# A change to a kernel

A Trainium2 kernel in raw Bass. Each change is traced through the code before it is run; then its result is given, and at the end why.

## The kernel

This version passes the check below. Parts that the changes do not touch are left out, as marked.

~~~python
import concourse.bass as bass
from concourse import mybir
from contextlib import ExitStack
F32 = mybir.dt.float32
I32 = mybir.dt.int32
ALU = mybir.AluOpType
ACT = mybir.ActivationFunctionType
AX = mybir.AxisListType
def later(n, least):
    return not isinstance(n, int) or n >= least
def gnn_program(nc, x, src, dst, edge_type, W1, b1, W2, b2, eps, Wrel, rel_bias, Wloop, out):
    N, D = x.shape
    E, = src.shape
    R = Wrel.shape[0]
    P = 128
    C = D // P
    KT = 8
    GE = KT * P
    NG = -(-E // GE)
    TAIL = E - (NG - 1) * GE
    TAIL_P = TAIL // KT
    NB = 2
    GB = NG // NB
    SLOTS = 4
    ROUNDS = NG // SLOTS
    W = P
    NT = -(-N // P)
    LAST = (NT - 1) * P
    LEFT = N - LAST
    SPLIT = LEFT // 16 * 16
    EARLY = NT - 3
    ACC = N + W
    ST = 4
    SETS = (NT - 1) // ST
    PAIRS = SETS // 2
    FREE_BANKS = 2
    NCONST = 9
    PLAN = 6
    MSG_BANK = (5, 6, 7, 5)
    NOWHERE = 1 << 14
    HALF = 0.5 ** 0.5
    LN_EPS = 1e-5
    NCH = R * D // 512
    RC = 512 // D
    assert NG == NB * GB and NG == SLOTS * ROUNDS and TAIL % KT == 0 and (NT - 1) % (2 * ST) == 0
    assert NOWHERE > N + W and NCH == 4 and C == 2
    h0_rows = nc.dram_tensor("h0_rows", (N, D), F32, kind="Internal").ap()
    msg_rows = nc.dram_tensor("msg_rows", (N, R * D), F32, kind="Internal").ap()
    msg_table = msg_rows.rearrange("n (r d) -> (n r) d", r=R)
    rest_rows = nc.dram_tensor("rest_rows", (N, D), F32, kind="Internal").ap()
    with ExitStack() as ctx:
        def sb(name, shape, dt=F32):
            return ctx.enter_context(nc.sbuf_tensor(name, shape, dt))
        def sem(name):
            return ctx.enter_context(nc.semaphore(name))
        sums = sb("sums", [P, C, ACC])
        rows = sb("rows", [P, SLOTS, KT, D])
        onehot = sb("onehot", [P, 2, KT, W])
        idx_all = sb("idx_all", [P, 2, NG, KT], I32)
        idx = sb("idx", [P, SLOTS, KT], I32)
        ready = sb("ready", [1, NG])
# ... lines 62 to 68 left out
        dst_all = sb("dst_all", [P, NG, KT])
# ... lines 70 to 81 left out
        w1 = sb("w1", [P, C, D])
        w2 = sb("w2", [P, C, D])
        wrel = sb("wrel", [P, C, R, D])
        wloop = sb("wloop", [P, C, D])
        b1_c = sb("b1_c", [P, C])
        b2_r = sb("b2_r", [P, D])
        bias_r = sb("bias_r", [P, D])
        eps1 = sb("eps1", [P, 1])
        lneps = sb("lneps", [P, 1])
        xin = sb("xin", [P, 2, ST, D])
        h_out = sb("h_out", [P, 2, ST, D])
        stats = sb("stats", [P, 2, ST, 6])
        meanvar = sb("meanvar", [P, 2, ST, 2])
        std = sb("std", [P, 2, ST])
        rstd = sb("rstd", [P, 2, ST])
        shift = sb("shift", [P, 2, ST])
# ... lines 98 to 100 left out
        msg = sb("msg", [P, R * D])
        turned = sb("turned", [P, C, P])
        x_in = sb("x_in", [P, D])
        x_b2 = sb("x_b2", [P, D])
        x1_bias = sb("x1_bias", [P, D])
        rest = sb("rest", [P, D])
        h1 = sb("h1", [P, D])
        out_sb = sb("out_sb", [P, D])
        room = [rows[:, n].rearrange("p k (b f) -> p (k b f)", b=1) for n in range(SLOTS)]
        def as_blocks(ap):
            return ap.rearrange("p (b e) -> p b e", b=NB)
        src_raw, type_raw, dst_raw = (as_blocks(room[n].bitcast(I32)) for n in (0, 1, 2))
        src_f, type_f, to_msg_f, dst_f = (as_blocks(room[n]) for n in (3, 0, 1, 0))
        psum = ctx.enter_context(nc.psum_tensor("psum", [P, 8, 512], F32))
        bank = [psum[:, n] for n in range(8)]
        s_pad = sem("s_pad")
        s_lists = sem("s_lists")
        s_float = sem("s_float")
        s_const = sem("s_const")
        s_iota = sem("s_iota")
        s_ident = sem("s_ident")
        s_weights = sem("s_weights")
        s_eps_in = sem("s_eps_in")
        s_eps = sem("s_eps")
        s_listT = sem("s_listT")
        s_listC = sem("s_listC")
# ... lines 127 to 130 left out
        s_max = sem("s_max")
        s_maxT = sem("s_maxT")
        s_flag = sem("s_flag")
        s_xin = [sem(f"s_xin{n}") for n in range(2)]
        s_stats = sem("s_stats")
        s_mv = sem("s_mv")
        s_std = sem("s_std")
        s_rstd = sem("s_rstd")
        s_shift = sem("s_shift")
        s_h0 = sem("s_h0")
        s_h0t = sem("s_h0t")
        s_self = sem("s_self")
        s_h0st = [sem(f"s_h0st{n}") for n in range(2)]
        s_free = [sem(f"s_free{n}") for n in range(SLOTS)]
        s_idx = [sem(f"s_idx{n}") for n in range(SLOTS)]
# ... lines 146 to 152 left out
        s_x = sem("s_x")
# ... lines 154 to 172 left out
        s_msgst = sem("s_msgst")
        s_restst = sem("s_restst")
        s_rin = sem("s_rin")
# ... lines 176 to 178 left out
        s_outst = sem("s_outst")
        s_pass = {e: sem(f"s_pass_{e}") for e in ("pool", "act", "dve")}
        set_rows = "(t p) d -> p t d"
        block = ctx.enter_context(nc.Block())
        def set_of(rows_ap, n):
            return rows_ap[bass.ds(n * ST * P, ST * P), :].rearrange(set_rows, p=P)
        @block.sync
        def _(sp):
            for n in range(2):
                sp.dma_start(xin[:, n], set_of(x, n)).then_inc(s_xin[n], 16)
            for to, of in ((eps1[:], eps.partition_broadcast(P)), (b2_r[:], b2.partition_broadcast(P)),
                           (bias_r[:], rel_bias.partition_broadcast(P)),
                           (w1[:], W1.rearrange("(k p) d -> p k d", p=P)),
                           (w2[:], W2.rearrange("(k p) d -> p k d", p=P)),
                           (wloop[:], Wloop.rearrange("(k p) d -> p k d", p=P)),
                           (wrel[:, 0], Wrel[:, 0:P].rearrange("r p d -> p r d")),
                           (wrel[:, 1], Wrel[:, P:D].rearrange("r p d -> p r d"))):
                sp.dma_start(to, of).then_inc(s_weights, 16)
            sp.dma_start(b1_c[:], b1.rearrange("(o p) -> p o", p=P), allow_slow_non_contiguous=True
                         ).then_inc(s_weights, 16)
            sp.wait_ge(s_pad, 1)
            for raw, flat in ((src_raw, src), (type_raw, edge_type), (dst_raw, dst)):
                g = 0
                for b, m in ((0, GB), (1, GB - 2), (1, 1)):
                    p0 = g - GB * b
                    sp.dma_start(raw[p0:p0 + m, b, :],
                                 flat[g * GE:(g + m) * GE].rearrange("(g e) -> g e", e=GE)).then_inc(s_lists, 16)
                    g += m
                sp.dma_start(raw[GB - 1:GB, 1, 0:TAIL],
                             flat[(NG - 1) * GE:E].rearrange("(g e) -> g e", g=1)).then_inc(s_lists, 16)
            def h0_set(i, n, s, tiles, then):
                sp.wait_ge(s_h0, n + 1)
                if tiles == ST:
                    sp.dma_start(set_of(h0_rows, n), h_out[:, s]).then_inc(s_h0st[s], 16)
                else:
                    for a, z in ((0, SPLIT), (SPLIT, LEFT)):
                        sp.dma_start(h0_rows[LAST + a:LAST + z, :], h_out[a:z, s, 0]).then_inc(s_h0st[s], 16)
                if then == ST:
                    sp.dma_start(xin[:, s], set_of(x, n + 2)).then_inc(s_xin[s], 16)
                elif then:
                    sp.dma_start(xin[0:LEFT, s, 0], x[LAST:N, :]).then_inc(s_xin[s], 16)
            with sp.Fori(0, PAIRS - 1) as i:
                for s in range(2):
                    h0_set(i, 2 * i + s, s, ST, ST)
            h0_set(PAIRS - 1, SETS - 2, 0, ST, 1)
            h0_set(PAIRS - 1, SETS - 1, 1, ST, 0)
            h0_set(PAIRS, SETS, 0, 1, 0)
            def feed(layer):
                with sp.Fori(0, ROUNDS) as i:
                    for b in range(SLOTS):
                        sp.wait_ge(s_free[b], i + (layer * ROUNDS + 1))
                        sp.dma_start(idx[:, b], idx_all[:, layer, bass.ds(SLOTS * i + b, 1), :].rearrange(
                            "p g k -> p (g k)")).then_inc(s_idx[b], 16)
            sp.wait_ge(s_listC, 4)
            feed(0)
            sp.wait_ge(s_listC, 8)
            feed(1)
        @block.gpsimd
        def _(pool):
            nc.gpsimd.iota(iota_i[:], pattern=[[1, W]], base=0, channel_multiplier=0)
            nc.gpsimd.iota(part_i[:], pattern=[[0, 1]], base=0, channel_multiplier=1).then_inc(s_const, 1)
            nc.gpsimd.memset(src_raw, 0)
            nc.gpsimd.memset(type_raw, 0)
            nc.gpsimd.memset(dst_raw, NOWHERE).then_inc(s_pad, 1)
            pool.wait_ge(s_lists, 16 * 12)
            nc.gpsimd.tensor_copy(src_f, src_raw).then_inc(s_float, 1)
            pool.wait_ge(s_float, 1)
            nc.gpsimd.tensor_copy(type_f, type_raw).then_inc(s_float, 1)
            pool.wait_ge(s_float, 2)
            nc.gpsimd.tensor_scalar(to_msg_f, src_f, float(R), None, ALU.mult).then_inc(s_float, 1)
            pool.wait_ge(s_float, 3)
            nc.gpsimd.tensor_tensor(to_msg_f, to_msg_f, type_f, ALU.add).then_inc(s_float, 1)
            pool.wait_ge(s_float, 4)
            nc.gpsimd.tensor_copy(dst_f, dst_raw).then_inc(s_float, 1)
            def gather(layer, table):
                with pool.Fori(0, ROUNDS) as i:
                    for b in range(SLOTS):
                        pool.wait_ge(s_idx[b], 16 * i + 16 * (layer * ROUNDS + 1))
                        pool.sem_inc(s_pass["pool"], 1)
                        for k in range(KT):
                            pool.indirect_dma_start(
                                out=rows[:, b, k], out_offset=None, in_=table,
                                in_offset=bass.IndirectOffsetOnAxis(ap=idx[:, b, k:k + 1], axis=0),
                            ).then_inc(s_rows[b], 16)
            pool.wait_ge(s_h0st[0], 16 * (PAIRS + 2))
            pool.wait_ge(s_h0st[1], 16 * PAIRS)
            pool.wait_ge(s_listT, 12)
            gather(0, h0_rows)
            pool.wait_ge(s_msgst, 16 * (NT + 1))
            gather(1, msg_table)
        @block.scalar
        def _(act):
            def h0_set(i, n, s, tiles):
                act.wait_ge(s_mv, n + 1)
                nc.scalar.activation(std[:, s, 0:tiles], meanvar[:, s, 0:tiles, 1], ACT.Sqrt,
                                     bias=lneps[:]).then_inc(s_std, 1)
                act.wait_ge(s_shift, n + 1)
                if later(n, 2):
                    act.wait_ge(s_h0t, n - 1)
                    act.wait_ge(s_h0st[s], 16 * i)
                for t in range(tiles):
                    last = nc.scalar.activation(h_out[:, s, t], xin[:, s, t], ACT.Relu,
                                                bias=shift[:, s, t:t + 1], scale=rstd[:, s, t:t + 1])
                last.then_inc(s_h0, 1)
            act.wait_ge(s_iota, 1)
            for s in range(2):
                h0_set(0, s, s, ST)
            with act.Fori(1, PAIRS) as i:
                for s in range(2):
                    h0_set(i, 2 * i + s, s, ST)
            h0_set(PAIRS, SETS, 0, 1)
            for n in range(3 * NB * 2):
                a, b, h = n // (NB * 2), n // 2 % NB, n % 2
                act.wait_ge(s_listT, n + 1)
                to = idx_all[:, a] if a < 2 else dst_all[:]
                nc.scalar.copy(to[:, b * GB:(b + 1) * GB, 4 * h:4 * h + 4].rearrange("p g k -> p k g"),
                               bank[4 + n % 4][:, 0:4 * GB].rearrange("p (k g) -> p k g", k=4)
                               ).then_inc(s_listC, 1)
            act.wait_ge(s_weights, 16 * NCONST)
            act.wait_ge(s_plan, PLAN)
            early = act.value_load(tile_i[0:1, NG:NG + 1], min_val=0, max_val=EARLY)
            act.dma_start(x_in[:], x[0:P, :]).then_inc(s_x, 16)
            def load(to, rows_ap, j, count):
                if isinstance(j, int) and j == NT - 1:
                    act.dma_start(to[0:LEFT], rows_ap[LAST:N, :]).then_inc(count, 16)
                elif not isinstance(j, int) or j < NT:
                    act.dma_start(to[:], rows_ap[bass.ds(j * P, P), :]).then_inc(count, 16)
            def store(rows_ap, j, of, count):
                if isinstance(j, int) and j == NT - 1:
                    for a, z in ((0, SPLIT), (SPLIT, LEFT)):
                        act.dma_start(rows_ap[LAST + a:LAST + z, :], of[a:z]).then_inc(count, 16)
                else:
                    act.dma_start(rows_ap[bass.ds(j * P, P), :], of[:]).then_inc(count, 16)
            def messages(j, n):
                act.wait_ge(s_msg[n], j + 1)
                nc.scalar.copy(msg[:, 512 * n:512 * (n + 1)], bank[MSG_BANK[n]]).then_inc(s_msgc[n], 1)
            def dense(j, g, done):
                act.wait_ge(s_y1, j + 1)
# ... lines 317 to 319 left out
                last.then_inc(s_hid, 1)
                nc.scalar.copy(sums[:, :, bass.ds(j * P, P)], zeros[:]).then_inc(s_zero, 1)
                act.wait_ge(s_mv3, j + 1)
                nc.scalar.activation(std[:, 0, 0:1], meanvar[:, 0, 0, 1:2], ACT.Sqrt,
                                     bias=lneps[:]).then_inc(s_std3, 1)
                act.wait_ge(s_xb, j + 1)
                load(x_in, x, j + 1, s_x)
                act.wait_ge(s_shift3, j + 1)
                nc.scalar.activation(h1[:], x1[:], ACT.Relu, bias=shift[:, 0, 0:1], scale=rstd[:, 0, 0:1]
                                     ).then_inc(s_h1, 1)
                act.wait_ge(s_h1tp, j + 1)
                nc.scalar.copy(h1t[:], bank[4][:, 0:C * P].rearrange("p (c n) -> p c n", c=C)
                               ).then_inc(s_h1t, 1)
                act.wait_ge(s_msgst, 16 * j)
                messages(j, 0)
                messages(j, 2)
                for n in range(NCH):
                    act.wait_ge(s_msgc[n], j + 1)
                store(msg_rows, j, msg, s_msgst)
                act.wait_ge(s_rest, j + 1)
                store(rest_rows, j, rest, s_restst)
            def finish(j, g, done):
                if g is not None:
                    act.wait_ge(s_added, g + (done + FREE_BANKS))
                act.sem_inc(s_pass["act"], 1)
                nc.scalar.copy(turned[:], sums[:, :, bass.ds(j * P, P)]).then_inc(s_fin, 1)
                act.wait_ge(s_out, j + 1)
                store(out, j, out_sb, s_outst)
                load(rest, rest_rows, j + 1, s_rin)
            def tiles(layer, work):
                with act.Fori(0, ROUNDS) as i:
                    for b in range(SLOTS):
                        g = SLOTS * i + b
                        turn = act.value_load(turn_i[0:1, bass.ds(g, 1)], min_val=0, max_val=1)
                        with act.If(turn == 1):
                            j = act.value_load(tile_i[0:1, bass.ds(g, 1)], min_val=0, max_val=EARLY)
                            work(j, g, layer * NG)
                act.wait_ge(s_sums, layer + 1)
                with act.Fori(early, NT - 2) as j:
                    work(j, None, 0)
                for j in (NT - 2, NT - 1):
                    work(j, None, 0)
            tiles(0, dense)
            act.wait_ge(s_restst, 16 * (NT + 1))
            load(rest, rest_rows, 0, s_rin)
            tiles(1, finish)
            act.wait_ge(s_outst, 16 * (NT + 1))
        @block.vector
        def _(dve):
            def stage_in(i, n, s, tiles):
                dve.wait_ge(s_xin[s], 16 * (i + 1))
                for t in range(tiles):
                    last = nc.vector.bn_stats(stats[:, s, t], xin[:, s, t])
                last.then_inc(s_stats, 1)
                dve.wait_ge(s_stats, n + 1)
                dve.sem_inc(s_pass["dve"], 1)
                for t in range(tiles):
                    last = nc.vector.bn_aggr(meanvar[:, s, t], stats[:, s, t])
                last.then_inc(s_mv, 1)
            def stage_norm(n, s, tiles):
                dve.wait_ge(s_std, n + 1)
                nc.vector.reciprocal(rstd[:, s, 0:tiles], std[:, s, 0:tiles]).then_inc(s_rstd, 1)
                dve.wait_ge(s_rstd, n + 1)
                nc.vector.scalar_tensor_tensor(out=shift[:, s, 0:tiles], in0=meanvar[:, s, 0:tiles, 0],
                                               scalar=-1.0, in1=rstd[:, s, 0:tiles],
                                               op0=ALU.mult, op1=ALU.mult).then_inc(s_shift, 1)
            def stage_self(n, s, tiles):
                at = n * (ST * P) if tiles == ST else LAST
                dve.wait_ge(s_h0t, n + 1)
                for c in range(C):
                    last = nc.vector.tensor_scalar(sums[:, c, bass.ds(at, tiles * P)],
                                                   bank[2 * s + c][:, 0:tiles * P], eps1[:], None, ALU.mult)
                last.then_inc(s_self, 1)
            nc.vector.memset(lneps[:], LN_EPS)
            nc.vector.memset(first[:], 0.0)
            nc.vector.memset(zeros[:], 0.0)
# ... lines 396 to 400 left out
            nc.vector.tensor_copy(iota_w[:], iota_i[:])
            nc.vector.tensor_copy(part_f[:], part_i[:]).then_inc(s_iota, 1)
            dve.wait_ge(s_iota, 2)
            nc.vector.memset(first[0:1, :], 1.0)
            nc.vector.tensor_scalar(ident[:], iota_w[:], part_f[:], None, ALU.is_equal).then_inc(s_ident, 1)
            dve.wait_ge(s_weights, 16 * NCONST)
            nc.vector.tensor_scalar_add(eps1[:], eps1[:], 1.0).then_inc(s_eps, 1)
            dve.wait_ge(s_eps, 1)
            stage_in(0, 0, 0, ST)
            stage_norm(0, 0, ST)
            stage_in(0, 1, 1, ST)
            stage_self(0, 0, ST)
            stage_norm(1, 1, ST)
            with dve.Fori(1, PAIRS) as i:
                for s in range(2):
                    stage_in(i, 2 * i + s, s, ST)
                    stage_self(2 * i + s - 1, 1 - s, ST)
                    stage_norm(2 * i + s, s, ST)
            stage_in(PAIRS, SETS, 0, 1)
            stage_self(SETS - 1, 1, ST)
            stage_norm(SETS, 0, 1)
            stage_self(SETS, 0, 1)
            dve.wait_ge(s_base, 1)
            nc.vector.tensor_copy(base_f[:], bank[0][:, 0:NG])
            nc.vector.tensor_copy(base_i[:], bank[0][:, 0:NG]).then_inc(s_base_c, 1)
            dve.wait_ge(s_base_c, 1)
            nc.vector.tensor_tensor(local[:, 0:NG], dst_all[:], base_f[:].unsqueeze(2).broadcast_to([P, NG, KT]),
                                    ALU.subtract).then_inc(s_local, 1)
            dve.wait_ge(s_local, 1)
            mid = onehot[:, 0:2].rearrange("p q k w -> p (q k w)")[:, 0:NG * KT].rearrange("p (g k) -> p g k", k=KT)
            nc.vector.tensor_scalar(mid, local[:, 0:NG], -(W - 1) / 2, None, ALU.add).then_inc(s_viol, 1)
            dve.wait_ge(s_viol, 1)
            nc.vector.tensor_reduce(check[:, 0:1], mid[:, 0:NG - 1], axis=AX.XY, op=ALU.max,
# ... lines 434 to 469 left out
            def one_hots(q, nodes, dests):
                return nc.vector.tensor_tensor(
                    onehot[:, q], nodes.unsqueeze(1).broadcast_to([P, KT, W]),
                    dests.rearrange("p g k -> p (g k)").unsqueeze(2).broadcast_to([P, KT, W]), ALU.is_equal)
            def add(q, at):
                cols = sums[:, :, bass.ds(at, W)]
                return nc.vector.tensor_tensor(cols, cols, psum[:, 2 * q:2 * q + C, 0:W], ALU.add)
            early = dve.value_load(tile_i[0:1, NG:NG + 1], min_val=0, max_val=EARLY)
            def accumulate(layer, before, after):
# ... lines 479 to 497 left out
                with dve.Else():
                    done = layer * NG * NT
                    with dve.Fori(0, ROUNDS) as i:
                        for b in range(SLOTS):
# ... lines 502 to 514 left out
                            dve.sem_inc(s_free[b], 1)
                    dve.wait_ge(s_added, done + NG * NT + FREE_BANKS)
                dve.sem_inc(s_sums, 1)
                with dve.Fori(early, NT) as j:
                    before(j)
                    after(j)
            dve.wait_ge(s_self, SETS + 1)
            dve.sem_inc(s_added, FREE_BANKS)
            def dense_before(j):
                dve.wait_ge(s_x, 16 * j + 16)
                nc.vector.tensor_tensor(x_b2[:], x_in[:], b2_r[:], ALU.add).then_inc(s_xb, 1)
                dve.wait_ge(s_xb, j + 1)
                dve.wait_ge(s_y2, j + 1)
                nc.vector.tensor_tensor(x1[:], x_b2[:], bank[4][:, C * P:C * P + D], ALU.add).then_inc(s_x1, 1)
                dve.wait_ge(s_x1, j + 1)
                nc.vector.bn_stats(stats[:, 0, 0], x1[:]).then_inc(s_stats3, 1)
                dve.wait_ge(s_stats3, j + 1)
                dve.sem_inc(s_pass["dve"], 1)
                nc.vector.bn_aggr(meanvar[:, 0, 0], stats[:, 0, 0]).then_inc(s_mv3, 1)
                dve.wait_ge(s_std3, j + 1)
                nc.vector.reciprocal(rstd[:, 0, 0:1], std[:, 0, 0:1]).then_inc(s_rstd3, 1)
                dve.wait_ge(s_rstd3, j + 1)
                nc.vector.scalar_tensor_tensor(out=shift[:, 0, 0:1], in0=meanvar[:, 0, 0, 0:1], scalar=-1.0,
                                               in1=rstd[:, 0, 0:1], op0=ALU.mult, op1=ALU.mult
                                               ).then_inc(s_shift3, 1)
                nc.vector.tensor_tensor(x1_bias[:], x1[:], bias_r[:], ALU.add).then_inc(s_x1b, 1)
            def messages(j, n):
                dve.wait_ge(s_msg[n], j + 1)
                nc.vector.tensor_copy(msg[:, 512 * n:512 * (n + 1)], bank[MSG_BANK[n]]).then_inc(s_msgc[n], 1)
            def dense_after(j):
                dve.wait_ge(s_msgst, 16 * j)
                messages(j, 1)
                dve.wait_ge(s_x1b, j + 1)
                dve.wait_ge(s_restst, 16 * j)
                dve.wait_ge(s_loop, j + 1)
                nc.vector.scalar_tensor_tensor(out=rest[:], in0=bank[4][:, C * P:C * P + D], scalar=HALF,
                                               in1=x1_bias[:], op0=ALU.mult, op1=ALU.add).then_inc(s_rest, 1)
                messages(j, 3)
            accumulate(0, dense_before, dense_after)
            def finish(j):
                dve.wait_ge(s_rin, 16 * j + 16)
                dve.wait_ge(s_outst, 16 * j)
                dve.wait_ge(s_fint, j + 1)
                nc.vector.scalar_tensor_tensor(out=out_sb[:], in0=bank[5][:, 0:D], scalar=HALF,
                                               in1=rest[:], op0=ALU.mult, op1=ALU.add).then_inc(s_out, 1)
# ... lines 560 to 562 left out
        def _(pe):
            for b in range(SLOTS):
                pe.sem_inc(s_free[b], 1)
            pe.wait_ge(s_ident, 1)
            def turn_h0(n, s, tiles):
                pe.wait_ge(s_h0, n + 1)
                if later(n, 2):
                    pe.wait_ge(s_self, n - 1)
                for t in range(tiles):
                    for c in range(C):
                        last = nc.tensor.transpose(bank[2 * s + c][:, t * P:(t + 1) * P],
                                                   h_out[:, s, t, c * P:(c + 1) * P], ident[:])
                last.then_inc(s_h0t, 1)
            for s in range(2):
                turn_h0(s, s, ST)
            with pe.Fori(1, PAIRS) as i:
                for s in range(2):
                    turn_h0(2 * i + s, s, ST)
            turn_h0(SETS, 0, 1)
            n = 0
            for flat, ready in ((src_f, 1), (to_msg_f, 4), (dst_f, 5)):
                pe.wait_ge(s_float, ready)
                for b in range(NB):
                    for h in range(2):
                        if n >= 4:
                            pe.wait_ge(s_listC, n - 3)
                        for k in range(4):
                            last = nc.tensor.transpose(bank[4 + n % 4][:, k * GB:(k + 1) * GB],
                                                       flat[0:GB, b, 4 * h + k:GE:KT], ident[0:GB, 0:GB])
                        last.then_inc(s_listT, 1)
                        n += 1
            pe.wait_ge(s_listC, n)
            pe.wait_ge(s_self, SETS + 1)
            nc.tensor.matmul(bank[0][:, 0:NG], first[:], dst_all[:, :, 0], start=True, stop=True
                             ).then_inc(s_base, 1)
            pe.wait_ge(s_max, 1)
# ... lines 599 to 602 left out
            def window_sums(b, q):
                for k in range(KT):
                    for c in range(C):
                        last = nc.tensor.matmul(bank[2 * q + c][:, 0:W], rows[:, b, k, c * P:(c + 1) * P],
                                                onehot[:, q, k], start=k == 0, stop=k == KT - 1)
                return last
            early = pe.value_load(tile_i[0:1, NG:NG + 1], min_val=0, max_val=EARLY)
            def accumulate(layer, before, after):
# ... lines 611 to 637 left out
                with pe.Fori(early, NT) as j:
                    before(j)
                    after(j)
            pe.wait_ge(s_weights, 16 * NCONST)
            def dense_before(j):
                pe.wait_ge(s_rest, j)
                for o in range(C):
                    for k in range(C):
                        last = nc.tensor.matmul(bank[4][:, o * P:(o + 1) * P], w1[:, k, o * P:(o + 1) * P],
                                                sums[:, k, bass.ds(j * P, P)], start=k == 0, stop=k == C - 1)
                last.then_inc(s_y1, 1)
                pe.wait_ge(s_hid, j + 1)
                for k in range(C):
                    last = nc.tensor.matmul(bank[4][:, C * P:C * P + D], hidden[:, k], w2[:, k],
                                            start=k == 0, stop=k == C - 1)
                last.then_inc(s_y2, 1)
            def messages(j, n):
                for k in range(C):
                    last = nc.tensor.matmul(bank[MSG_BANK[n]], h1t[:, k],
                                            wrel[:, k, RC * n:RC * (n + 1)].rearrange("p r d -> p (r d)"),
                                            start=k == 0, stop=k == C - 1)
                last.then_inc(s_msg[n], 1)
# ... lines 660 to 675 left out
            def finish(j):
                pe.wait_ge(s_fin, j + 1)
                pe.wait_ge(s_out, j)
                for c in range(C):
                    last = nc.tensor.transpose(bank[5][:, c * P:(c + 1) * P], turned[:, c], ident[:])
                last.then_inc(s_fint, 1)
            pe.wait_ge(s_msgc[3], NT)
            accumulate(1, lambda j: None, finish)
_INS = ['x', 'src', 'dst', 'edge_type_8', 'L0_gnn_W1', 'L0_gnn_b1', 'L0_gnn_W2', 'L0_gnn_b2', 'L0_gnn_eps',
        'L1_gnn_weight', 'L1_gnn_h_bias', 'L1_gnn_loop_weight']
def kernel(**inputs):
# ... lines 687 to 692 left out
    for name in _INS:
        a = _np.ascontiguousarray(inputs[name])
        arrays[f"in_{name}_dram"] = a
        args.append(nc.dram_tensor(f"in_{name}_dram", a.shape, _mybir.dt.from_np(a.dtype), kind="ExternalInput").ap())
    out = nc.dram_tensor("out_dram", inputs['x'].shape, _mybir.dt.float32, kind="ExternalOutput").ap()
# ... lines 698 to 701 left out
~~~

## The check

Each version is built for the chip and then run in the instruction-level simulator with its race detector on. The run must end, and the outputs must be finite and agree with the reference within bounds. A version can fail by a data race, a semaphore race, a deadlock, NaN or inf, wrong values, a read of memory that it has not written, or a refusal by the build. The simulator fills memory that was never written with NaN and refuses most reads of bytes that still belong to an earlier tile.

## Change 1, to the kernel above

~~~diff
--- before.py
+++ after.py
@@ -28,26 +28,28 @@
     LAST = (NT - 1) * P
     LEFT = N - LAST
     SPLIT = LEFT // 16 * 16
-    EARLY = NT - 3
+    EARLY = NT - 1
     ACC = N + W
     ST = 4
     SETS = (NT - 1) // ST
-    PAIRS = SETS // 2
+    XS = 4
+    TURNS = SETS // XS
     FREE_BANKS = 2
-    NCONST = 9
+    NCONST = 8
     PLAN = 6
     MSG_BANK = (5, 6, 7, 5)
+    PAD_P = (GB - 1) // 32 * 32
     NOWHERE = 1 << 14
     HALF = 0.5 ** 0.5
     LN_EPS = 1e-5
     NCH = R * D // 512
     RC = 512 // D
-    assert NG == NB * GB and NG == SLOTS * ROUNDS and TAIL % KT == 0 and (NT - 1) % (2 * ST) == 0
+    assert NG == NB * GB and NG == SLOTS * ROUNDS and TAIL % KT == 0 and (NT - 1) % (XS * ST) == 0
     assert NOWHERE > N + W and NCH == 4 and C == 2
     h0_rows = nc.dram_tensor("h0_rows", (N, D), F32, kind="Internal").ap()
-    msg_rows = nc.dram_tensor("msg_rows", (N, R * D), F32, kind="Internal").ap()
+    msg_rows = nc.dram_tensor("msg_rows", (NT * P, R * D), F32, kind="Internal").ap()
     msg_table = msg_rows.rearrange("n (r d) -> (n r) d", r=R)
-    rest_rows = nc.dram_tensor("rest_rows", (N, D), F32, kind="Internal").ap()
+    rest_rows = nc.dram_tensor("rest_rows", (NT * P, D), F32, kind="Internal").ap()
     with ExitStack() as ctx:
         def sb(name, shape, dt=F32):
             return ctx.enter_context(nc.sbuf_tensor(name, shape, dt))
@@ -88,7 +90,7 @@
         bias_r = sb("bias_r", [P, D])
         eps1 = sb("eps1", [P, 1])
         lneps = sb("lneps", [P, 1])
-        xin = sb("xin", [P, 2, ST, D])
+        xin = sb("xin", [P, XS, ST, D])
         h_out = sb("h_out", [P, 2, ST, D])
         stats = sb("stats", [P, 2, ST, 6])
         meanvar = sb("meanvar", [P, 2, ST, 2])
@@ -106,11 +108,12 @@
         rest = sb("rest", [P, D])
         h1 = sb("h1", [P, D])
         out_sb = sb("out_sb", [P, D])
-        room = [rows[:, n].rearrange("p k (b f) -> p (k b f)", b=1) for n in range(SLOTS)]
+        room = [wrel[:, 0], wrel[:, 1], msg[:].rearrange("p (r d) -> p r d", r=R),
+                onehot[:].rearrange("p q k w -> p (q k w)").rearrange("p (r d) -> p r d", r=R)]
         def as_blocks(ap):
-            return ap.rearrange("p (b e) -> p b e", b=NB)
-        src_raw, type_raw, dst_raw = (as_blocks(room[n].bitcast(I32)) for n in (0, 1, 2))
-        src_f, type_f, to_msg_f, dst_f = (as_blocks(room[n]) for n in (3, 0, 1, 0))
+            return ap[0:GB].rearrange("p r d -> p (r d)").rearrange("p (b e) -> p b e", b=NB)
+        raws = src_raw, type_raw, dst_raw = [as_blocks(room[n].bitcast(I32)) for n in range(3)]
+        src_f, src_scaled, to_msg_f, dst_f = (as_blocks(room[n]) for n in (3, 0, 1, 2))
         psum = ctx.enter_context(nc.psum_tensor("psum", [P, 8, 512], F32))
         bank = [psum[:, n] for n in range(8)]
         s_pad = sem("s_pad")
@@ -131,7 +134,7 @@
         s_max = sem("s_max")
         s_maxT = sem("s_maxT")
         s_flag = sem("s_flag")
-        s_xin = [sem(f"s_xin{n}") for n in range(2)]
+        s_xin = [sem(f"s_xin{n}") for n in range(XS)]
         s_stats = sem("s_stats")
         s_mv = sem("s_mv")
         s_std = sem("s_std")
@@ -139,7 +142,7 @@
         s_shift = sem("s_shift")
         s_h0 = sem("s_h0")
         s_h0t = sem("s_h0t")
-        s_self = sem("s_self")
+        s_self = [sem(f"s_self{n}") for n in range(C)]
         s_h0st = [sem(f"s_h0st{n}") for n in range(2)]
         s_free = [sem(f"s_free{n}") for n in range(SLOTS)]
         s_idx = [sem(f"s_idx{n}") for n in range(SLOTS)]
@@ -184,20 +187,11 @@
             return rows_ap[bass.ds(n * ST * P, ST * P), :].rearrange(set_rows, p=P)
         @block.sync
         def _(sp):
-            for n in range(2):
+            for n in range(XS):
                 sp.dma_start(xin[:, n], set_of(x, n)).then_inc(s_xin[n], 16)
-            for to, of in ((eps1[:], eps.partition_broadcast(P)), (b2_r[:], b2.partition_broadcast(P)),
-                           (bias_r[:], rel_bias.partition_broadcast(P)),
-                           (w1[:], W1.rearrange("(k p) d -> p k d", p=P)),
-                           (w2[:], W2.rearrange("(k p) d -> p k d", p=P)),
-                           (wloop[:], Wloop.rearrange("(k p) d -> p k d", p=P)),
-                           (wrel[:, 0], Wrel[:, 0:P].rearrange("r p d -> p r d")),
-                           (wrel[:, 1], Wrel[:, P:D].rearrange("r p d -> p r d"))):
-                sp.dma_start(to, of).then_inc(s_weights, 16)
-            sp.dma_start(b1_c[:], b1.rearrange("(o p) -> p o", p=P), allow_slow_non_contiguous=True
-                         ).then_inc(s_weights, 16)
+            sp.dma_start(eps1[:], eps.partition_broadcast(P)).then_inc(s_eps_in, 16)
             sp.wait_ge(s_pad, 1)
-            for raw, flat in ((src_raw, src), (type_raw, edge_type), (dst_raw, dst)):
+            for raw, flat in zip(raws, (src, edge_type, dst)):
                 g = 0
                 for b, m in ((0, GB), (1, GB - 2), (1, 1)):
                     p0 = g - GB * b
@@ -206,23 +200,21 @@
                     g += m
                 sp.dma_start(raw[GB - 1:GB, 1, 0:TAIL],
                              flat[(NG - 1) * GE:E].rearrange("(g e) -> g e", g=1)).then_inc(s_lists, 16)
-            def h0_set(i, n, s, tiles, then):
+            def h0_set(n, s):
                 sp.wait_ge(s_h0, n + 1)
-                if tiles == ST:
-                    sp.dma_start(set_of(h0_rows, n), h_out[:, s]).then_inc(s_h0st[s], 16)
+                if isinstance(n, int) and n == SETS:
+                    for a, z in ((0, SPLIT), (SPLIT, LEFT)):
+                        sp.dma_start(h0_rows[LAST + a:LAST + z, :], h_out[a:z, s % 2, 0]).then_inc(s_h0st[s % 2], 16)
                 else:
-                    for a, z in ((0, SPLIT), (SPLIT, LEFT)):
-                        sp.dma_start(h0_rows[LAST + a:LAST + z, :], h_out[a:z, s, 0]).then_inc(s_h0st[s], 16)
-                if then == ST:
-                    sp.dma_start(xin[:, s], set_of(x, n + 2)).then_inc(s_xin[s], 16)
-                elif then:
-                    sp.dma_start(xin[0:LEFT, s, 0], x[LAST:N, :]).then_inc(s_xin[s], 16)
-            with sp.Fori(0, PAIRS - 1) as i:
-                for s in range(2):
-                    h0_set(i, 2 * i + s, s, ST, ST)
-            h0_set(PAIRS - 1, SETS - 2, 0, ST, 1)
-            h0_set(PAIRS - 1, SETS - 1, 1, ST, 0)
-            h0_set(PAIRS, SETS, 0, 1, 0)
+                    sp.dma_start(set_of(h0_rows, n), h_out[:, s % 2]).then_inc(s_h0st[s % 2], 16)
+            with sp.Fori(0, TURNS - 1) as i:
+                for s in range(XS):
+                    h0_set(XS * i + s, s)
+                    sp.dma_start(xin[:, s], set_of(x, XS * i + s + XS)).then_inc(s_xin[s], 16)
+            h0_set(SETS - XS, 0)
+            sp.dma_start(xin[0:LEFT, 0, 0], x[LAST:N, :]).then_inc(s_xin[0], 16)
+            for s in range(1, XS + 1):
+                h0_set(SETS - XS + s, s)
             def feed(layer):
                 with sp.Fori(0, ROUNDS) as i:
                     for b in range(SLOTS):
@@ -231,25 +223,20 @@
                             "p g k -> p (g k)")).then_inc(s_idx[b], 16)
             sp.wait_ge(s_listC, 4)
             feed(0)
-            sp.wait_ge(s_listC, 8)
+            sp.wait_ge(s_listC, 12)
             feed(1)
         @block.gpsimd
         def _(pool):
             nc.gpsimd.iota(iota_i[:], pattern=[[1, W]], base=0, channel_multiplier=0)
             nc.gpsimd.iota(part_i[:], pattern=[[0, 1]], base=0, channel_multiplier=1).then_inc(s_const, 1)
-            nc.gpsimd.memset(src_raw, 0)
-            nc.gpsimd.memset(type_raw, 0)
-            nc.gpsimd.memset(dst_raw, NOWHERE).then_inc(s_pad, 1)
             pool.wait_ge(s_lists, 16 * 12)
             nc.gpsimd.tensor_copy(src_f, src_raw).then_inc(s_float, 1)
+            nc.gpsimd.tensor_copy(dst_f, dst_raw).then_inc(s_float, 1)
             pool.wait_ge(s_float, 1)
-            nc.gpsimd.tensor_copy(type_f, type_raw).then_inc(s_float, 1)
-            pool.wait_ge(s_float, 2)
-            nc.gpsimd.tensor_scalar(to_msg_f, src_f, float(R), None, ALU.mult).then_inc(s_float, 1)
-            pool.wait_ge(s_float, 3)
-            nc.gpsimd.tensor_tensor(to_msg_f, to_msg_f, type_f, ALU.add).then_inc(s_float, 1)
+            nc.gpsimd.tensor_scalar(src_scaled, src_f, float(R), None, ALU.mult).then_inc(s_float, 1)
+            nc.gpsimd.tensor_copy(to_msg_f, type_raw).then_inc(s_float, 1)
             pool.wait_ge(s_float, 4)
-            nc.gpsimd.tensor_copy(dst_f, dst_raw).then_inc(s_float, 1)
+            nc.gpsimd.tensor_tensor(to_msg_f, to_msg_f, src_scaled, ALU.add).then_inc(s_float, 1)
             def gather(layer, table):
                 with pool.Fori(0, ROUNDS) as i:
                     for b in range(SLOTS):
@@ -260,55 +247,68 @@
                                 out=rows[:, b, k], out_offset=None, in_=table,
                                 in_offset=bass.IndirectOffsetOnAxis(ap=idx[:, b, k:k + 1], axis=0),
                             ).then_inc(s_rows[b], 16)
-            pool.wait_ge(s_h0st[0], 16 * (PAIRS + 2))
-            pool.wait_ge(s_h0st[1], 16 * PAIRS)
-            pool.wait_ge(s_listT, 12)
+            pool.wait_ge(s_h0st[0], 16 * (SETS // 2 + 2))
+            pool.wait_ge(s_h0st[1], 16 * (SETS // 2))
             gather(0, h0_rows)
-            pool.wait_ge(s_msgst, 16 * (NT + 1))
+            pool.wait_ge(s_msgst, 16 * NT)
             gather(1, msg_table)
         @block.scalar
         def _(act):
-            def h0_set(i, n, s, tiles):
+            def std_set(n, s, tiles):
                 act.wait_ge(s_mv, n + 1)
-                nc.scalar.activation(std[:, s, 0:tiles], meanvar[:, s, 0:tiles, 1], ACT.Sqrt,
+                nc.scalar.activation(std[:, s % 2, 0:tiles], meanvar[:, s % 2, 0:tiles, 1], ACT.Sqrt,
                                      bias=lneps[:]).then_inc(s_std, 1)
+            def self_set(n, s, tiles):
+                act.wait_ge(s_h0t, n + 1)
+                act.sem_inc(s_pass["act"], 1)
+                nc.scalar.activation(sums[:, 1, bass.ds(n * (ST * P), tiles * P)],
+                                     bank[2 * (s % 2) + 1][:, 0:tiles * P], ACT.Copy, scale=eps1[:]
+                                     ).then_inc(s_self[1], 1)
+            def h0_set(n, s, stores, tiles):
                 act.wait_ge(s_shift, n + 1)
                 if later(n, 2):
                     act.wait_ge(s_h0t, n - 1)
-                    act.wait_ge(s_h0st[s], 16 * i)
+                    act.wait_ge(s_h0st[s % 2], 16 * stores)
                 for t in range(tiles):
-                    last = nc.scalar.activation(h_out[:, s, t], xin[:, s, t], ACT.Relu,
-                                                bias=shift[:, s, t:t + 1], scale=rstd[:, s, t:t + 1])
+                    last = nc.scalar.activation(h_out[:, s % 2, t], xin[:, s, t], ACT.Relu,
+                                                bias=shift[:, s % 2, t:t + 1], scale=rstd[:, s % 2, t:t + 1])
                 last.then_inc(s_h0, 1)
-            act.wait_ge(s_iota, 1)
-            for s in range(2):
-                h0_set(0, s, s, ST)
-            with act.Fori(1, PAIRS) as i:
-                for s in range(2):
-                    h0_set(i, 2 * i + s, s, ST)
-            h0_set(PAIRS, SETS, 0, 1)
+            def set_step(n, s, stores, tiles):
+                std_set(n, s, tiles)
+                if later(n, 1):
+                    self_set(n - 1, s - 1, ST)
+                h0_set(n, s, stores, tiles)
+            act.wait_ge(s_eps, 1)
+            for s in range(XS):
+                set_step(s, s, s // 2, ST)
+            with act.Fori(1, TURNS) as i:
+                for s in range(XS):
+                    set_step(XS * i + s, s, XS // 2 * i + s // 2, ST)
+            set_step(SETS, 0, SETS // 2, 1)
+            self_set(SETS, 0, 1)
             for n in range(3 * NB * 2):
                 a, b, h = n // (NB * 2), n // 2 % NB, n % 2
                 act.wait_ge(s_listT, n + 1)
-                to = idx_all[:, a] if a < 2 else dst_all[:]
+                to = (idx_all[:, 0], dst_all[:], idx_all[:, 1])[a]
                 nc.scalar.copy(to[:, b * GB:(b + 1) * GB, 4 * h:4 * h + 4].rearrange("p g k -> p k g"),
                                bank[4 + n % 4][:, 0:4 * GB].rearrange("p (k g) -> p k g", k=4)
                                ).then_inc(s_listC, 1)
+            for to, of in ((b2_r[:], b2.partition_broadcast(P)),
+                           (bias_r[:], rel_bias.partition_broadcast(P)),
+                           (w1[:], W1.rearrange("(k p) d -> p k d", p=P)),
+                           (w2[:], W2.rearrange("(k p) d -> p k d", p=P)),
+                           (wloop[:], Wloop.rearrange("(k p) d -> p k d", p=P)),
+                           (wrel[:, 0], Wrel[:, 0:P].rearrange("r p d -> p r d")),
+                           (wrel[:, 1], Wrel[:, P:D].rearrange("r p d -> p r d"))):
+                act.dma_start(to, of).then_inc(s_weights, 16)
+            act.dma_start(b1_c[:], b1.rearrange("(o p) -> p o", p=P), allow_slow_non_contiguous=True
+                          ).then_inc(s_weights, 16)
             act.wait_ge(s_weights, 16 * NCONST)
             act.wait_ge(s_plan, PLAN)
             early = act.value_load(tile_i[0:1, NG:NG + 1], min_val=0, max_val=EARLY)
             act.dma_start(x_in[:], x[0:P, :]).then_inc(s_x, 16)
-            def load(to, rows_ap, j, count):
-                if isinstance(j, int) and j == NT - 1:
-                    act.dma_start(to[0:LEFT], rows_ap[LAST:N, :]).then_inc(count, 16)
-                elif not isinstance(j, int) or j < NT:
-                    act.dma_start(to[:], rows_ap[bass.ds(j * P, P), :]).then_inc(count, 16)
-            def store(rows_ap, j, of, count):
-                if isinstance(j, int) and j == NT - 1:
-                    for a, z in ((0, SPLIT), (SPLIT, LEFT)):
-                        act.dma_start(rows_ap[LAST + a:LAST + z, :], of[a:z]).then_inc(count, 16)
-                else:
-                    act.dma_start(rows_ap[bass.ds(j * P, P), :], of[:]).then_inc(count, 16)
+            def tile_of(rows_ap, j):
+                return rows_ap[bass.ds(j * P, P), :]
             def messages(j, n):
                 act.wait_ge(s_msg[n], j + 1)
                 nc.scalar.copy(msg[:, 512 * n:512 * (n + 1)], bank[MSG_BANK[n]]).then_inc(s_msgc[n], 1)
@@ -323,7 +323,12 @@
                 nc.scalar.activation(std[:, 0, 0:1], meanvar[:, 0, 0, 1:2], ACT.Sqrt,
                                      bias=lneps[:]).then_inc(s_std3, 1)
                 act.wait_ge(s_xb, j + 1)
-                load(x_in, x, j + 1, s_x)
+                act.sem_inc(s_pass["act"], 1)
+                with act.If(j < NT - 2):
+                    act.dma_start(x_in[:], tile_of(x, nc.s_assert_within(
+                        j + 1, 1, NT - 2))).then_inc(s_x, 16)
+                with act.Else():
+                    act.dma_start(x_in[0:LEFT], x[LAST:N, :]).then_inc(s_x, 16)
                 act.wait_ge(s_shift3, j + 1)
                 nc.scalar.activation(h1[:], x1[:], ACT.Relu, bias=shift[:, 0, 0:1], scale=rstd[:, 0, 0:1]
                                      ).then_inc(s_h1, 1)
@@ -335,17 +340,23 @@
                 messages(j, 2)
                 for n in range(NCH):
                     act.wait_ge(s_msgc[n], j + 1)
-                store(msg_rows, j, msg, s_msgst)
+                act.dma_start(tile_of(msg_rows, j), msg[:]).then_inc(s_msgst, 16)
                 act.wait_ge(s_rest, j + 1)
-                store(rest_rows, j, rest, s_restst)
+                act.dma_start(tile_of(rest_rows, j), rest[:]).then_inc(s_restst, 16)
             def finish(j, g, done):
                 if g is not None:
                     act.wait_ge(s_added, g + (done + FREE_BANKS))
                 act.sem_inc(s_pass["act"], 1)
                 nc.scalar.copy(turned[:], sums[:, :, bass.ds(j * P, P)]).then_inc(s_fin, 1)
                 act.wait_ge(s_out, j + 1)
-                store(out, j, out_sb, s_outst)
-                load(rest, rest_rows, j + 1, s_rin)
+                act.sem_inc(s_pass["act"], 1)
+                with act.If(j < NT - 1):
+                    whole = nc.s_assert_within(j, 0, NT - 2)
+                    act.dma_start(tile_of(out, whole), out_sb[:]).then_inc(s_outst, 16)
+                    act.dma_start(rest[:], tile_of(rest_rows, whole + 1)).then_inc(s_rin, 16)
+                with act.Else():
+                    for a, z in ((0, SPLIT), (SPLIT, LEFT)):
+                        act.dma_start(out[LAST + a:LAST + z, :], out_sb[a:z]).then_inc(s_outst, 16)
             def tiles(layer, work):
                 with act.Fori(0, ROUNDS) as i:
                     for b in range(SLOTS):
@@ -355,13 +366,11 @@
                             j = act.value_load(tile_i[0:1, bass.ds(g, 1)], min_val=0, max_val=EARLY)
                             work(j, g, layer * NG)
                 act.wait_ge(s_sums, layer + 1)
-                with act.Fori(early, NT - 2) as j:
-                    work(j, None, 0)
-                for j in (NT - 2, NT - 1):
+                with act.Fori(early, NT) as j:
                     work(j, None, 0)
             tiles(0, dense)
-            act.wait_ge(s_restst, 16 * (NT + 1))
-            load(rest, rest_rows, 0, s_rin)
+            act.wait_ge(s_restst, 16 * NT)
+            act.dma_start(rest[:], rest_rows[0:P, :]).then_inc(s_rin, 16)
             tiles(1, finish)
             act.wait_ge(s_outst, 16 * (NT + 1))
         @block.vector
@@ -369,14 +378,15 @@
             def stage_in(i, n, s, tiles):
                 dve.wait_ge(s_xin[s], 16 * (i + 1))
                 for t in range(tiles):
-                    last = nc.vector.bn_stats(stats[:, s, t], xin[:, s, t])
+                    last = nc.vector.bn_stats(stats[:, s % 2, t], xin[:, s, t])
                 last.then_inc(s_stats, 1)
                 dve.wait_ge(s_stats, n + 1)
                 dve.sem_inc(s_pass["dve"], 1)
                 for t in range(tiles):
-                    last = nc.vector.bn_aggr(meanvar[:, s, t], stats[:, s, t])
+                    last = nc.vector.bn_aggr(meanvar[:, s % 2, t], stats[:, s % 2, t])
                 last.then_inc(s_mv, 1)
             def stage_norm(n, s, tiles):
+                s %= 2
                 dve.wait_ge(s_std, n + 1)
                 nc.vector.reciprocal(rstd[:, s, 0:tiles], std[:, s, 0:tiles]).then_inc(s_rstd, 1)
                 dve.wait_ge(s_rstd, n + 1)
@@ -384,12 +394,13 @@
                                                scalar=-1.0, in1=rstd[:, s, 0:tiles],
                                                op0=ALU.mult, op1=ALU.mult).then_inc(s_shift, 1)
             def stage_self(n, s, tiles):
-                at = n * (ST * P) if tiles == ST else LAST
                 dve.wait_ge(s_h0t, n + 1)
-                for c in range(C):
-                    last = nc.vector.tensor_scalar(sums[:, c, bass.ds(at, tiles * P)],
-                                                   bank[2 * s + c][:, 0:tiles * P], eps1[:], None, ALU.mult)
-                last.then_inc(s_self, 1)
+                nc.vector.tensor_scalar(sums[:, 0, bass.ds(n * (ST * P), tiles * P)],
+                                        bank[2 * (s % 2)][:, 0:tiles * P], eps1[:], None, ALU.mult
+                                        ).then_inc(s_self[0], 1)
+            for raw, pad in zip(raws, (0, 0, NOWHERE)):
+                last = nc.vector.memset(raw[PAD_P:GB, 1, TAIL:GE], pad)
+            last.then_inc(s_pad, 1)
             nc.vector.memset(lneps[:], LN_EPS)
             nc.vector.memset(first[:], 0.0)
             nc.vector.memset(zeros[:], 0.0)
@@ -403,21 +414,22 @@
             dve.wait_ge(s_iota, 2)
             nc.vector.memset(first[0:1, :], 1.0)
             nc.vector.tensor_scalar(ident[:], iota_w[:], part_f[:], None, ALU.is_equal).then_inc(s_ident, 1)
-            dve.wait_ge(s_weights, 16 * NCONST)
+            dve.wait_ge(s_eps_in, 16)
             nc.vector.tensor_scalar_add(eps1[:], eps1[:], 1.0).then_inc(s_eps, 1)
             dve.wait_ge(s_eps, 1)
             stage_in(0, 0, 0, ST)
             stage_norm(0, 0, ST)
-            stage_in(0, 1, 1, ST)
-            stage_self(0, 0, ST)
-            stage_norm(1, 1, ST)
-            with dve.Fori(1, PAIRS) as i:
-                for s in range(2):
-                    stage_in(i, 2 * i + s, s, ST)
-                    stage_self(2 * i + s - 1, 1 - s, ST)
-                    stage_norm(2 * i + s, s, ST)
-            stage_in(PAIRS, SETS, 0, 1)
-            stage_self(SETS - 1, 1, ST)
+            for s in range(1, XS):
+                stage_in(0, s, s, ST)
+                stage_self(s - 1, s - 1, ST)
+                stage_norm(s, s, ST)
+            with dve.Fori(1, TURNS) as i:
+                for s in range(XS):
+                    stage_in(i, XS * i + s, s, ST)
+                    stage_self(XS * i + s - 1, s - 1, ST)
+                    stage_norm(XS * i + s, s, ST)
+            stage_in(TURNS, SETS, 0, 1)
+            stage_self(SETS - 1, XS - 1, ST)
             stage_norm(SETS, 0, 1)
             stage_self(SETS, 0, 1)
             dve.wait_ge(s_base, 1)
@@ -427,7 +439,7 @@
             nc.vector.tensor_tensor(local[:, 0:NG], dst_all[:], base_f[:].unsqueeze(2).broadcast_to([P, NG, KT]),
                                     ALU.subtract).then_inc(s_local, 1)
             dve.wait_ge(s_local, 1)
-            mid = onehot[:, 0:2].rearrange("p q k w -> p (q k w)")[:, 0:NG * KT].rearrange("p (g k) -> p g k", k=KT)
+            mid = onehot[:].rearrange("p q k w -> p (q k w)")[:, 0:NG * KT].rearrange("p (g k) -> p g k", k=KT)
             nc.vector.tensor_scalar(mid, local[:, 0:NG], -(W - 1) / 2, None, ALU.add).then_inc(s_viol, 1)
             dve.wait_ge(s_viol, 1)
             nc.vector.tensor_reduce(check[:, 0:1], mid[:, 0:NG - 1], axis=AX.XY, op=ALU.max,
@@ -518,8 +530,10 @@
                 with dve.Fori(early, NT) as j:
                     before(j)
                     after(j)
-            dve.wait_ge(s_self, SETS + 1)
+            for c in range(C):
+                dve.wait_ge(s_self[c], SETS + 1)
             dve.sem_inc(s_added, FREE_BANKS)
+            dve.wait_ge(s_weights, 16 * NCONST)
             def dense_before(j):
                 dve.wait_ge(s_x, 16 * j + 16)
                 nc.vector.tensor_tensor(x_b2[:], x_in[:], b2_r[:], ALU.add).then_inc(s_xb, 1)
@@ -565,22 +579,24 @@
                 pe.sem_inc(s_free[b], 1)
             pe.wait_ge(s_ident, 1)
             def turn_h0(n, s, tiles):
+                s %= 2
                 pe.wait_ge(s_h0, n + 1)
                 if later(n, 2):
-                    pe.wait_ge(s_self, n - 1)
+                    for c in range(C):
+                        pe.wait_ge(s_self[c], n - 1)
                 for t in range(tiles):
                     for c in range(C):
                         last = nc.tensor.transpose(bank[2 * s + c][:, t * P:(t + 1) * P],
                                                    h_out[:, s, t, c * P:(c + 1) * P], ident[:])
                 last.then_inc(s_h0t, 1)
-            for s in range(2):
+            for s in range(XS):
                 turn_h0(s, s, ST)
-            with pe.Fori(1, PAIRS) as i:
-                for s in range(2):
-                    turn_h0(2 * i + s, s, ST)
+            with pe.Fori(1, TURNS) as i:
+                for s in range(XS):
+                    turn_h0(XS * i + s, s, ST)
             turn_h0(SETS, 0, 1)
             n = 0
-            for flat, ready in ((src_f, 1), (to_msg_f, 4), (dst_f, 5)):
+            for flat, ready in ((src_f, 1), (dst_f, 2), (to_msg_f, 5)):
                 pe.wait_ge(s_float, ready)
                 for b in range(NB):
                     for h in range(2):
@@ -591,8 +607,9 @@
                                                        flat[0:GB, b, 4 * h + k:GE:KT], ident[0:GB, 0:GB])
                         last.then_inc(s_listT, 1)
                         n += 1
-            pe.wait_ge(s_listC, n)
-            pe.wait_ge(s_self, SETS + 1)
+            pe.wait_ge(s_listC, 8)
+            for c in range(C):
+                pe.wait_ge(s_self[c], SETS + 1)
             nc.tensor.matmul(bank[0][:, 0:NG], first[:], dst_all[:, :, 0], start=True, stop=True
                              ).then_inc(s_base, 1)
             pe.wait_ge(s_max, 1)
~~~

### Trace

1. Inventory, in diff order.
 - Constants: `EARLY` goes NT-3 to NT-1. `XS = 4` and `TURNS = SETS // XS` replace PAIRS. `NCONST` goes 9 to 8, `PAD_P` is new, and `msg_rows` and `rest_rows` grow to NT*P rows.
 - Buffers: `xin` has 4 slots. List scratch moves from `rows` to wrel[:,0], wrel[:,1], msg and onehot.
 - Semaphores: `s_xin` has 4 and `s_self` has 2.
 - sync: eps loads alone on `s_eps_in`, stores follow the four-slot turn, and feed(1) waits for `s_listC` 12.
 - gpsimd: the pad memsets go, the conversions are reordered, and gather(0) drops its `s_listT` wait.
 - scalar: channel half 1 of the self term (banks 1 and 3), the weight DMAs, and `If/Else` for the last tile.
 - vector: pad memsets, self half 0 (banks 0 and 2), and new weight waits.
 - tensor: waits on both `s_self`, list order src, dst, msg, and `s_listC` 8 before the base matmul.

2. xin turns. `s_xin[s]` is waited at 16*(i+1). At i=0 the first loads give 16. Sync trip i loads set 4i+s+4 after `sp.wait_ge(s_h0, n + 1)`, so trip 0 slot 2 loads set 6, read at i=1 with 32. The last trip, i=TURNS-2, loads sets SETS-4 to SETS-1. Slot 0 gets one more load for set SETS, making TURNS+1 loads against `stage_in(TURNS, SETS, 0, 1)`. The bn_stats read precedes `s_mv`, `s_std`, `s_shift` and `s_h0`, so reload follows both readers.

3. h_out stores. Set n waits for `16 * stores`. For n=2, stores is 1; in the loop it is 2i+s//2, which is n//2; for SETS it is SETS//2. Slot parity agrees, including sync's s=4 for n=SETS. Totals are SETS/2+2 on the even semaphore and SETS/2 on the odd, as gpsimd waits. At each intermediate wait only one store per semaphore is in flight.

4. Could the new self step on scalar close a cycle? For n=1 scalar issues std(1), waits `s_h0t` 1 for self(0), then waits `s_shift` 2. Vector does stage_in(1), stage_self(0) on `s_h0t` 1, then norm(1) on `s_std` 2, already given. Tensor's turn 0 needs only `s_h0` 1. For a middle n, turn(n-1) needs `s_self` n-2, meaning self(n-3), issued in step n-2 on both engines. For n=SETS, self(SETS-1) and then self(SETS) follow. No cycle.

5. Indices: `s - 1` is -1 at s=0, and -1 % 2 is 1, so scalar reads bank 3 and vector bank 2, where turn_h0 of the odd set wrote. Tensor rewrites that pair only after `s_self[c]` n-1 for both c. Scalar and vector never share a bank here. The last self writes columns at SETS*512 = LAST, P wide, inside N+W.
 The operand is legal: an ACTIVATE may read fp32 PSUM, write SBUF and take a [P,1] scale. eps1 is ready under `act.wait_ge(s_eps, 1)`. That inc also follows the lneps memset in vector's strict FIFO, which covers the dropped `s_iota` wait.

6. Single-parity statistics. shift[s%2] is rewritten by norm(n) after stage_self(n-1) waited `s_h0t` n, which implies h0(n-1) and h0(n-2) completed. std[s%2] is rewritten after scalar waited `s_shift` n-1, past the reciprocal. meanvar is rewritten after `s_std` n-1. All have an edge.

7. Pads. Vector sets `raw[PAD_P:GB, 1, TAIL:GE]`, at most 32 partitions from a multiple of 32. DMAs then fill rows 0..GB-2 of block 1 wholly and row GB-1 up to TAIL. Block 0 has GB whole rows. So every scratch byte in 0:GB is written, and `s_pad` orders the overlap. A zero-width slice would need TAIL = GE; E is not printed, but the separate tail code points to a shorter tail.

8. Conversions. src_f goes to onehot (1), and dst_f in place in msg (2). After `s_float` 1, src_scaled overwrites wrel0, whose raw was read by the first copy. to_msg_f converts wrel1 in place (4). After 4, the add reads both. Can wait 1 be met by the dst copy? Each Q7 core takes instructions in order and completion needs all eight, so the src copy comes first. Wait 4 also covers cross-core reads. Tensor waits 1, 2, 5 match.

9. Scratch reuse. Vector's `mid` writes onehot after `s_base`. Tensor issues base after waiting `s_float` 5 and `s_listC` 8, so src_scaled's read of onehot and the src transposes are over. Weight DMAs to wrel follow scalar's `s_listT` 12, itself after `s_float` 5, so all readers are done. msg is first rewritten after `s_msg`, later in tensor order than its transposes. rows is no longer scratch, so gather(0) needs no listT wait.

10. List order. n=0..3 fill idx_all[:,0], n=4..7 dst_all, n=8..11 idx_all[:,1]. feed(0) waits 4, base waits 8 and feed(1) waits 12: each covers its reader.

11. Tensor no longer waits for `s_listC` 12. Could it write banks 4..7 while scalar still copies n=8..11? Banks 5..7 are next written by messages after h1t, a scalar output behind those copies. Bank 4 is first written by y1, after `pe.wait_ge(s_weights, 16 * NCONST)`. Those DMAs are issued by scalar behind copy 8, but the Trainium skill says issue is not completion for preceding engine work, so this is an indirect edge. In time, copy 8 is followed by three more waits for transposes, eight DMAs with about 2 µs latency each, then the plan and the first tile, so overlap is remote. A strict detector might still object. Left-out lines 599-602 and tensor's accumulate decide which bank the check transpose uses and what else is waited. This stays open.

12. Weights. Seven loop entries plus b1_c make 8 = NCONST. Scalar waits, vector has the new wait ahead of dense_before, and tensor waits before its dense work.

13. Last tile in dense. j<NT-2 loads x tile j+1, at most NT-2, ending at LAST. j=NT-2 loads the LEFT rows. j=NT-1 repeats that load after `s_xb` NT, with no later reader; its increment makes `s_x` 16*(NT+1), never waited beyond 16*NT. Rows past LEFT in x_in keep the previous tile's finite data. Full-tile stores fit NT*P rows, one DMA each: waits 16*NT on `s_restst` and `s_msgst` match. Indices stay below N*R.

14. finish. j<NT-1 stores out and loads rest tile j+1, at most NT-1. `s_rin` reaches 16*NT, which vector waits for at j=NT-1. `s_outst` ends at 16*(NT-1)+32 = 16*(NT+1). sums for j=NT-1 ends at NT*P, below N+W. EARLY=NT-1 widens the bounds, and the final `Fori(early, NT)` still has at least one trip. The plan computation is left out.

15. Space: xin grows by 8 KiB; N and several buffers are not printed, so no total can be formed.

16. Weighing. Counts, banks and lifetimes close everywhere visible. The riskiest new access is y1's write of bank 4 against list copy 8, held only by `pe.wait_ge(s_weights, 16 * NCONST)`. Next are space and the unseen plan. The forecast is a pass, with a data race as the main alternative.

Verdict before the run: it passes the check (chance of passing: 75 in 100).

### Result

The version failed with a data race.

~~~text
PsumBankConflict: PSUM bank conflict (core 0): PE WRITE(psum) and the earlier Activation READ(psum) both use PSUM bank 4, partitions 0-31, and nothing orders them: the earlier instruction is Activation instruction #84 and engine PE is only synchronized with Activation instructions through #83.
Prior Instruction I-714 : ACT TensorCopy wait:S[s_listT]>=9 out=[dt.int32@idx_all_set+1568:[[3136, 128], [1, 4], [8, 98]]] in=[dt.float32@psum_set+2048:[[4096, 128], [1, 392]]]  update:S[s_listC]++1
Current Instruction I-3250 :  PE Matmult out=[dt.float32@psum_set+2048:[[4096, 128], [1, 128]]] in=[dt.float32@sums_set:R[PE_tmp_3248][[12756, 128], [1, 128]], dt.float32@w1_set:[[512, 128], [1, 128]]] start_tensor_calc=True stop_tensor_calc=False tile_size=(128, 128) tile_position=(0, 0) 
~~~

## Trying a fix

Step 11 left this open. The earlier instruction I-714, waiting for `s_listT` 9, is list copy n=8 from bank 4; I-3250 is y1. Tensor knows scalar through #83, copy n=7, by `pe.wait_ge(s_listC, 8)`. `s_weights` orders nothing here: a tensor wait for `s_listC` 12 before dense work would.

~~~diff
--- before.py
+++ after.py
@@ -657,4 +657,5 @@
                     after(j)
             pe.wait_ge(s_weights, 16 * NCONST)
+            pe.wait_ge(s_listC, 12)
             def dense_before(j):
                 pe.wait_ge(s_rest, j)
~~~

The twelfth increment sits on the last list copy, so all scalar reads of banks 4 to 7 end before y1, while the base matmul keeps its wait at 8. Scalar makes those copies before any dense work and needs only transposes that tensor issued earlier, so no cycle arises. No space or count changes. The remaining risk is a fault later in the run, in the last-tile branches or layer 1, which the first message hid. Chance of passing: 88 in 100.

The patched version failed with a semaphore race.

~~~text
SemaphoreRace: The program ends on core 0 but no engine of the core is ordered after these semaphore increments. Wait for each on core 0 before the program ends (a plain Pool drain also waits for Pool's own DMAs):
  semaphore $151 s_x: Activation (I-1131) (incremented it to 800)
~~~

### A second try, on top of the first

The first fault is gone: the bank 4 conflict no longer appears, and the run reached the program's end, where a fault it hid shows. The message names `s_x`, incremented to 800 by Activation (I-1131), with no engine ordered after it. Scalar loads tile 0 of x once, then `dense` loads again for every j from 0 to NT-1, so `s_x` ends at 16*(NT+1); 800 gives NT = 49. Vector waits for `16 * j + 16`, at most 784. The extra load comes from the new `act.If(j < NT - 2)`, whose Else also runs at j=NT-1; the old `load` issued nothing there. Step 13 saw the spare increment and judged it harmless. A repair must wait for it before the end. Scalar's closing wait is the place, since it keeps the two-way branch. `s_rin`, `s_msgst`, `s_restst` and `s_outst` have waits for their last counts.

~~~diff
--- before.py
+++ after.py
@@ -373,4 +373,5 @@
             act.dma_start(rest[:], rest_rows[0:P, :]).then_inc(s_rin, 16)
             tiles(1, finish)
+            act.wait_ge(s_x, 16 * (NT + 1))
             act.wait_ge(s_outst, 16 * (NT + 1))
         @block.vector
~~~

The closing wait for 16*(NT+1) = 800 counts every increment of `s_x`, so scalar is ordered after the last load. The count is reachable: one load up front and NT in `dense`, each adding 16, and the run itself reported 800. No buffer or order changes elsewhere. The message names only this semaphore, so no second unwaited one is expected; what remains is the comparison of outputs, whose tile arithmetic closes in steps 13 and 14. Chance of passing: 92 in 100.

The patched version passed the check.

The patched version passes, not run on a chip. Between them the runs confirm both waits: the first ends the bank 4 conflict, the second the unwaited `s_x`. Both cure their faults. The first holds tensor's dense work behind all twelve list copies; the base matmul keeps its wait for 8. "A repair must wait for it" is too narrow: skipping the `x_in` load at `j` = NT-1 would also do, untested.

## Why change 1 failed

Before the change, `pe.wait_ge(s_listC, n)`, with n = 12, stood before the base matmul and covered all the list copies. The Trainium skill's PSUM page decides the first fault: the sequencer waits for earlier instructions to be dispatched, not completed, so the increment of a DMA issued later on scalar does not show that a copy has ended.

The second rule comes from the check's message: some engine must be ordered after each DMA's increment before the program ends, even where nobody reads the loaded data.

A bank collision on a chip can corrupt the read and raise an error, by the same page. Whether the accesses can meet in time was not run.

The trace in hindsight. Step 11 reached the exact pair, then weighed it by time: "overlap is remote". It let a likely delay stand in for an order, although it had just stated that issue is not completion. It also said that a strict detector "might still object", and the check includes a race detector. The step should have ended as a finding.

Step 16 called the access "held only by `pe.wait_ge(s_weights, 16 * NCONST)`", which is false: that wait does not hold it. Step 11's account of banks 5 to 7 is sound as far as tensor's wait for `s_h1t` stands in the left-out lines, since `s_h1t` comes from a scalar compute instruction behind the copies in a strict FIFO.

Step 13 counted the second fault exactly, 16*(NT+1) increments "never waited beyond 16*NT", and asked only whether a reader followed. It did not ask who waits for that load before the program ends, and step 16 then said that the counts close.

To carry over. When a change lowers a semaphore wait that guarded several PSUM banks, find for each bank the next writer, and a wait ahead of it for a completion increment of each uncovered reader or of a later compute instruction in that reader's strict FIFO. A DMA issued later on the reader's queue, with neither a wait for the read nor a drain ahead of it, does not supply one, however long it takes. Where a change adds a DMA, also find the wait (or, for Pool's own DMAs, the plain Pool drain that the message names) that covers its last increment before the program ends, even if nothing reads its data.
